# A change to a kernel

A Trainium2 kernel in raw Bass. Each change is traced through the code before it is run; then its result is given, and at the end why.

## The inputs

From the reference program:

~~~python
kernel_name = 'mk_xattn_ffn_d2_seqx_r4_43a457'
~~~

The reference program's inputs, by name, type and shape:

~~~text
x: float32 [16, 256, 256]
ctx_1024: float32 [16, 256, 256]
L0_xattn_igate_w: float32 [8, 768]
L0_xattn_igate_b: float32 [8]
L0_xattn_fgate_w: float32 [8, 768]
L0_xattn_fgate_b: float32 [8]
L0_xattn_ln_scale: float32 [256]
L0_ffn_gate_w: float32 [16, 256]
L0_ffn_Wg: float32 [16, 512, 256]
L0_ffn_Wu: float32 [16, 512, 256]
L0_ffn_Wd: float32 [16, 256, 512]
L0_ffn_Ws_g: float32 [512, 256]
L0_ffn_Ws_u: float32 [512, 256]
L0_ffn_Ws_d: float32 [256, 512]
L1_ffn_Wg: float32 [256, 8]
L1_ffn_bg: float32 [8]
L1_ffn_W1: float32 [8, 256, 1024]
L1_ffn_b1: float32 [8, 1024]
L1_ffn_W2: float32 [8, 1024, 256]
L1_ffn_b2: float32 [8, 256]
L1_ffn_gamma: float32 [256]
L1_ffn_beta: float32 [256]
~~~

## The kernel

This version passes the check below. Parts that the changes do not touch are left out, as marked.

~~~python
import numpy as np
import concourse.bass as bass
from concourse import mybir
from contextlib import ExitStack
FP = mybir.dt.float32
BF = mybir.dt.bfloat16
U32 = mybir.dt.uint32
I32 = mybir.dt.int32
FR = mybir.dt.float32r
ALU = mybir.AluOpType
ACT = mybir.ActivationFunctionType
AX = mybir.AxisListType
B, S, D, NH = 16, 256, 256, 8
N = B * S
E0, F0, CAP = 16, 512, 32
E1, H1 = 8, 1024
# ... lines 17 to 19 left out
EPS = 1e-5
# ... lines 21 to 23 left out
class Sig:
    def __init__(self, sem):
        self.sem, self.n, self.end, self.at = sem, 0, 0, {}
    def up(self, *key, by=1):
        self.n += by
        self.at[key] = self.n
        return self.sem, by
    def of(self, *key):
        if not self.end:
            return self.sem, 1
        return self.sem, self.at[key]
    def all(self):
        return self.sem, self.end or 1
# ... lines 37 to 50 left out
    def of(self, *use):
        return self.got.get(use, self.banks[0].t)
# ... lines 53 to 59 left out
def build(nc, A, out):
    ctx = ExitStack()
    with ctx:
        sigs = []
        def sig(name):
            s = Sig(ctx.enter_context(nc.semaphore(name)))
            sigs.append(s)
            return s
        def ring(name, n):
            return [sig(f"{name}{i}") for i in range(n)]
# ... lines 70 to 73 left out
        dACC = dram("dACC", [N, D])
# ... lines 75 to 87 left out
            def sb(self, name, shape, dt=FP):
                return self.st.enter_context(nc.sbuf_tensor(name, shape, dt))
            def ring(self, name, n, shape, dt=FP):
                return [self.sb(f"{name}{i}", shape, dt) for i in range(n)]
        def rows(b):
            return slice(256 * b, 256 * b + 256)
        def by_chunk(t):
            return t.rearrange("(c p) d -> p c d", p=128)
        def to_all(a, n):
            return a.rearrange("(a n) -> a n", a=1).to_broadcast([128, n])
        G = Mem()
        ctx.enter_context(G.st)
        ident = G.sb("ident", [128, 128])
        ones = G.sb("ones", [128, 256])
        hm4 = G.sb("hm4", [128, 4])
        tri = G.sb("tri", [128, 128])
        stri = G.sb("stri", [128, 128])
# ... lines 105 to 110 stand in the diff
        gw = M1.sb("gw", [128, 2, 4, 32])
        gb = M1.sb("gb", [128, 2])
        lns = M1.sb("lns", [128, D])
        rw = M1.sb("rw", [128, 2, E0])
# ... lines 115 to 280 left out
            def up(p, f, m):
                if p or f:
                    pe.wait_ge(*(a_ffn.of("gelu", *prev(p, f)) if m == 0 else v_ffn.of("gf", *prev(p, f))))
                if f == 0 and m == 0:
                    pe.wait_ge(*v_tail.of(2 * p + 1, "Hl"))
                    if p == 0:
                        pe.wait_ge(*v_w.of("ws", 2))
                n = 0
                for w, x in ((wsh, Hh), (wsh, Hl), (wsl, Hh)):
                    for k in range(2):
                        ins = pe.matmul(banks[4 + m].t[:, :], w[:, m, 512 * k + 128 * f:512 * k + 128 * f + 128],
                                        x[p % 2][:, k, :], start=n == 0, stop=n == 5)
                        n += 1
                ins.then_inc(*pe_ffn.up("up", p, f, m))
# ... lines 295 to 402 left out
        def dve_stage1(v):
# ... lines 404 to 422 left out
            def forget_1(g):
                v.wait_ge(*pe_prep.of("gate", g))
                if g == 0:
                    v.wait_ge(*small_ld.all())
                bank = misc.of("gate", g)
                v.tensor_scalar(r_z[:, :], bank[:, 256:512], gb[:, 1:2], None, ALU.add).then_inc(*v_prep.up("z0", g))
                v.tensor_scalar(r_ig[:, :], bank[:, 0:256], gb[:, 0:1], None, ALU.add).then_inc(*v_prep.up("rows", g))
# ... lines 430 to 527 left out
            def gate_up(p, f):
# ... lines 529 to 532 left out
                v.tensor_tensor(gf[:, :], gs[f % 2][:, :], banks[5].t[:, :], ALU.mult).then_inc(*v_ffn.up("gf", p, f))
            def add_down(p, tt):
                sum_down(v, p, tt)
            def route_max(r):
# ... lines 537 to 542 left out
                v.tensor_tensor(l3, l3, sm1[:, :].unsqueeze(2).to_broadcast([128, 16, E0]), ALU.subtract).then_inc(*v_rt.up("sub", r))
            def route_prob(r):
# ... lines 545 to 548 left out
                v.reciprocal(sm1[:, :], sm1[:, :]).then_inc(*v_rt.up("rec", r))
                v.wait_ge(*v_rt.of("rec", r))
                v.tensor_tensor(l3, l3, sm1[:, :].unsqueeze(2).to_broadcast([128, 16, E0]), ALU.mult).then_inc(*v_rt.up("prob", r))
# ... lines 552 to 583 left out
            def gate_weights():
                v.wait_ge(*gw_ld.all())
# ... lines 586 to 588 left out
            def other_weights():
                v.wait_ge(*rw_ld.all())
# ... lines 591 to 693 left out
        def act_stage1(a):
# ... lines 695 to 699 left out
            def forget_log(g):
# ... lines 701 to 703 left out
                a.activation(r_l[:, :], r_l[:, :], ACT.Ln, bias=ones[:, 0:1]).then_inc(*a_prep.up("ln", g))
            def forget_exp(g):
# ... lines 706 to 708 left out
                a.activation(r_wf[:, 128:256], r_nM[:, 128:256], ACT.Exp, bias=r_M[:, 127:128]).then_inc(*a_prep.up("wf", g))
            def cols_copy(g):
# ... lines 711 to 717 left out
                a.activation(cols[g % 2][:, 2:4, :], bank[:, 256:512].rearrange("p (i t) -> p i t", i=2), ACT.Identity,
                             scale=R32, bias=epsc[:, 0:1]).then_inc(*a_prep.up("cols", g, 0))
# ... lines 720 to 729 left out
            def decay(b, c):
# ... lines 731 to 738 left out
                for h in range(NH):
                    col = 32 * (b % 4) + h
                    ins = a.activation(Dm[b % 2][:, c, h, :], MB[b % 2][:, h, 128 * c:128 * c + 128], ACT.Exp,
                                       bias=cols[b // 4 % 2][:, c, col:col + 1])
# ... lines 743 to 778 left out
            for s in STEPS1:
# ... lines 780 to 819 left out
                else:
# ... lines 821 to 832 left out
                    if s == -3:
                        for m in range(3):
                            a.wait_ge(*ws_ld.all())
# ... lines 836 to 847 left out
                        q_copy(q)
        def pool_stage1(g):
            g.memset(ident[:, :], 0.0).then_inc(*const_g.up("id0"))
# ... lines 851 to 856 stand in the diff
                ins = g.memset(V[b][:, :, :, 32:33], 1.0)
            ins.then_inc(*const_g.up("V1"))
            g.wait_ge(*const_g.of("ones"))
# ... lines 860 to 870 left out
            def rsqrt(s, sig_, what, b):
                g.tensor_scalar(s[:, :, 9:10], s[:, :, 7:8], EPS, None, ALU.add).then_inc(*sig_.up(what + "+", b))
                g.wait_ge(*sig_.of(what + "+", b))
                g.tensor_tensor(s[:, :, 8:9], s[:, :, 9:10], mhalf[:, :].unsqueeze(1).to_broadcast([128, 2, 1]),
                                ALU.pow).then_inc(*sig_.up(what, b))
# ... lines 876 to 878 left out
            def weigh_v(b):
# ... lines 880 to 883 left out
                g.tensor_tensor(wV[b % 2][:, :, :], V[b % 2][:, 0, :, :],
                                cols[b // 4 % 2][:, 4, heads(b)].unsqueeze(2).to_broadcast([128, 8, 33]), ALU.mult).then_inc(*g_att.up("wV", b))
# ... lines 886 to 932 left out
        def sp_stage1(sp):
            def x_in(b):
                if b >= 4:
                    sp.wait_ge(*pe_prep.of("q", b - 4))
                sp.dma_start(xp[b % 4][:, :, :], by_chunk(A["x"][rows(b), :])).then_inc(*xp_ld[b % 4].up(b, by=16))
# ... lines 938 to 942 left out
            def ctx_in(b):
                if b >= 2:
                    sp.wait_ge(*pe_att.of("KV", b - 2))
                sp.dma_start(cb[b % 2][:, :, :], by_chunk(A["ctx"][rows(b), :])).then_inc(*cb_ld[b % 2].up(b, by=16))
            def residual_in(b):
                if b >= 2:
                    sp.wait_ge(*v_tail.of(b - 2, "x1"))
                sp.dma_start(xr[b % 2][:, :, :], by_chunk(A["x"][rows(b), :])).then_inc(*xr_ld[b % 2].up(b, by=16))
# ... lines 951 to 961 left out
            def h_out(b):
                sp.wait_ge(*v_tail.of(b, "Ht"))
                sp.dma_start(by_chunk(dH[rows(b), :]), Ht[b % 2][:, :, :]).then_inc(*H_st[b % 2].up(b, by=16))
# ... lines 965 to 978 left out
            def acc_out(p, tt):
                r0 = 512 * p + 128 * tt
                sp.wait_ge(*v_ffn.of("ys", p, tt))
                sp.dma_start(dACC[r0:r0 + 128, :], ys[tt][:, :]).then_inc(*acc_st[tt].up(p, by=16))
# ... lines 983 to 1017 left out
            for s in (*acc_st, *H_st):
                sp.wait_ge(*s.all())
# ... lines 1020 to 1039 left out
        w1_ld = sig("w1_loaded")
# ... lines 1041 to 1054 left out
            def up(x, f, m):
                bank = banks[2 * m + f % 2]
                was = bank.take(*((a_ex, "gelu", x, f) if m == 0 else (v_ex, "gf", x, f)))
                if was:
                    pe.wait_ge(*was)
                if f == 0:
                    pe.wait_ge(*v_ex.of("w", x, m))
                if f == 0 and m == 0:
                    pe.wait_ge(*v_ex.of("xl", x, 3))
                n = 0
                for a_, b_ in ((ewh, xeh), (ewl, xeh), (ewh, xel)):
                    for k in range(2):
                        ins = pe.matmul(bank.t[:, :], a_[m][x % 2][:, 512 * k + 128 * f:512 * k + 128 * f + 128],
                                        b_[x % 2][:, k, :], start=n == 0, stop=n == 5)
                        n += 1
                ins.then_inc(*pe_ex.up("up", x, f, m))
# ... lines 1071 to 1096 left out
        def dve_stage2(v):
# ... lines 1098 to 1106 left out
            def gate_up(x, f):
                v.wait_ge(*a_ex.of("gelu", x, f))
                v.wait_ge(*pe_ex.of("up", x, f, 1))
                v.tensor_tensor(egf[f % 2][:, :], eg[f % 2][:, :], banks[2 + f % 2].t[:, :], ALU.mult).then_inc(*v_ex.up("gf", x, f))
# ... lines 1111 to 1119 left out
            for x in range(E0):
# ... lines 1121 to 1130 left out
                if x == 3:
                    v.wait_ge(*sl_g.of("rows"))
                    v.tensor_scalar(sli[:, :], sli[:, :], TS - 1, None, ALU.bitwise_and).then_inc(*v_sl.up("in tile"))
                    v.wait_ge(*v_sl.of("in tile"))
                    v.tensor_scalar(slz[:, :, 1:2].bitcast(I32), sli[:, :].unsqueeze(2), N, None, ALU.add).then_inc(*v_sl.up("empty"))
# ... lines 1136 to 1182 left out
        def pool_stage2(g):
# ... lines 1184 to 1197 left out
            for s in H_st:
                g.wait_ge(*s.all())
            gather(0)
            gather(1)
            for x in range(E0 + 1):
                if x + 2 < E0:
                    gather(x + 2)
                if x == 1:
                    g.memset(slz[:, :, :], 0.0)
                    g.iota(sli[:, :], [[1, 8]], base=0, channel_multiplier=8).then_inc(*sl_g.up("rows"))
# ... lines 1208 to 1217 left out
        def sp_stage2(sp):
# ... lines 1219 to 1221 left out
            for x in range(E0):
# ... lines 1223 to 1225 left out
                if x == 5:
                    sp.wait_ge(*v_sl.of("empty"))
                    sp.dma_start(dSL.rearrange("(k p j) e -> p k (j e)", p=128, j=8),
                                 slz[:, :, :].rearrange("p j e -> p (j e)").unsqueeze(1).to_broadcast([128, SLROWS // 1024, 128])
                                 ).then_inc(*init_st.up("slots", by=16))
                if x % 2 == 0:
                    sp.dma_start(W1[:, x // 2, :, :], A["W1"][x // 2].rearrange("(k p) f -> p k f", p=128)).then_inc(*w1_ld.up(x, by=16))
# ... lines 1233 to 1235 left out
        FULL, PARTS = 2 * N // TS, E1 - 1
# ... lines 1237 to 1241 left out
                ORDER.append(FULL + t // 4 - 1)
        FIRST = ORDER.index(FULL)
        M6 = Mem()
# ... lines 1245 to 1252 stand in the diff
        rt3 = M4.ring("rt3", 2, [128, 4, 4, 8])
        c3T = M4.ring("c3T", 2, [128, 2, 512])
        mask3 = M4.sb("mask3", [128, 3, 128])
        w1r = M4.sb("w1r", [128, 2, E1])
        bgr = M4.sb("bgr", [128, E1])
        zer = M4.sb("zer", [128, 2, D])
        io8 = M4.sb("io8", [128, 8], I32)
        io8f = M4.sb("io8f", [128, 8])
        ti = M4.sb("ti", [128, FULL], I32)
        t256 = M4.sb("t256", [128, FULL])
        S3 = M4.ring("S3", 6, [128, 3, 128])
        sm3 = M4.ring("sm3", 2, [128, 2, 4, 16])
        en = M4.sb("en", [128, B // 2, 4, 2, 16])
        lg3 = M4.ring("lg3", 2, [128, 4, 8])
        v8 = M4.sb("v8", [128, 4, 8])
# ... lines 1268 to 1274 stand in the diff
        lo, hi, ov, key, own, val = (Q3[n // 4][:, n % 4, :].rearrange("p (t x) -> p t x", x=8) for n in range(6))
        code = M4.sb("code", [128, VISITS])
        codi = M4.sb("codi", [128, VISITS], I32)
        top = M4.sb("top", [128, FULL])
        picked = [zT[n][:, :, :].rearrange("p k (j t) -> p (k j) t", j=2) for n in range(2)]
        ln_ld, beta_st = sig("final_w_loaded"), sig("beta_added")
# ... lines 1281 to 1288 stand in the diff
        v_r3, c3_g = sig("dve_top2"), sig("pool_tables")
        sb3, qb3, tb3 = in_turn(banks[0:2]), in_turn(banks[2:4]), in_turn(banks[4:6])
        PAIRS = B // 2
        STEPS = range(PAIRS + 2)
        def at(j):
            return j if 0 <= j < PAIRS else None
        def chunks(b):
            return slice(2 * (b % 2), 2 * (b % 2) + 2)
        def pair_rows(j):
            return slice(512 * j, 512 * j + 512)
        def of_z(j):
            return sm3[j % 2][:, 0:2 if j >= 2 and at(j + 2) is not None else 1, :, :]
        def of_x(j):
            return sm3[j % 2][:, 1:2, :, :]
        def pe_stage3(pe):
            def own_scores(b):
                bank, was = sb3.take((b,), v_l1, "S", b)
# ... lines 1306 to 1315 left out
            def attend(b):
# ... lines 1317 to 1319 left out
                pe.wait_ge(*a_l1.of("Q", b))
                pe.wait_ge(*v_l1.of("S", b))
# ... lines 1322 to 1325 left out
            def z_transposed(b):
# ... lines 1327 to 1329 left out
                pe.wait_ge(*a_l1.of("z", b))
# ... lines 1331 to 1336 left out
            def logits(j):
# ... lines 1338 to 1340 left out
                if j == 0:
                    pe.wait_ge(*r3_ld.all())
                for c in range(4):
                    if c % 2 == 0:
                        pe.wait_ge(*a_l1.of("zT", 2 * j + c // 2))
# ... lines 1346 to 1378 left out
            pe.matmul(banks[6].t[:, 0:8], ones[:, 0:128], before[(PAIRS - 1) % 2][:, :, 4], start=True, stop=True).then_inc(*pe_l1.up("n"))
        def dve_stage3(v):
# ... lines 1381 to 1384 left out
            def mask_scores(b):
# ... lines 1386 to 1388 left out
                v.tensor_tensor(S3[b % 6][:, :, :], sb3.of(b)[:, 0:384].rearrange("p (m s) -> p m s", m=3),
                                mask3[:, :, :], ALU.mult).then_inc(*v_l1.up("S", b))
            def moments(s, t, to, j):
                for c in range(4):
                    ins = v.bn_stats(s[:, c, 0:6], t[:, c, :])
                ins.then_inc(*v_l1.up(to + "s", j))
                v.wait_ge(*v_l1.of(to + "s", j))
                for c in range(4):
                    ins = v.bn_aggr(s[:, c, 6:8], s[:, c, 0:6])
                ins.then_inc(*v_l1.up(to + "a", j))
            def x_eps(j):
                v.wait_ge(*v_l1.of("xa", j))
                s = of_x(j)
                v.tensor_scalar(s[:, :, :, 9:10], s[:, :, :, 7:8], EPS, None, ALU.add).then_inc(*v_l1.up("xv", j))
            def x_shift(j):
# ... lines 1404 to 1406 left out
                v.scalar_tensor_tensor(out=s[:, :, :, 10:11], in0=s[:, :, :, 6:7], scalar=-1.0, in1=s[:, :, :, 8:9],
                                       op0=ALU.mult, op1=ALU.mult).then_inc(*v_l1.up("xb", j))
            def z_eps(j):
                if j >= 2 and at(j + 2) is not None:
                    v.wait_ge(*v_l1.of("xa", j + 2))
                v.wait_ge(*v_l1.of("za", j))
                s = of_z(j)
                v.tensor_scalar(s[:, :, :, 9:10], s[:, :, :, 7:8], EPS, None, ALU.add).then_inc(*v_l1.up("zv", j))
            def z_shift(j):
# ... lines 1416 to 1418 left out
                    v.tensor_scalar(s[:, 1, :, 11:12], s[:, 1, :, 8:9], 1.0, None, ALU.add)
                v.scalar_tensor_tensor(out=s[:, :, :, 10:11], in0=s[:, :, :, 6:7], scalar=-1.0, in1=s[:, :, :, 8:9],
                                       op0=ALU.mult, op1=ALU.mult).then_inc(*v_l1.up("zb", j))
# ... lines 1422 to 1431 stand in the diff
            def z_stats(j):
# ... lines 1433 to 1439 stand in the diff
                                bgr[:, :].unsqueeze(1).to_broadcast([128, 4, 8]), ALU.add).then_inc(*v_l1.up("l", j))
            def fields(p):
                t = rt3[p % 2]
                return t[:, 0, :, :], t[:, 1:3, :, :], t[:, 3, :, :]
            def pick(p):
                i8f, oh, slot = fields(p)
                l = lg3[p % 2]
                v.wait_ge(*v_l1.of("l", p))
# ... lines 1448 to 1454 left out
                v.tensor_tensor(i8f[:, :, 2:3], v8[:, :, 1:2], v8[:, :, 0:1], ALU.subtract).then_inc(*v_r3.up(p, "gap"))
                v.wait_ge(*v_r3.of(p, "i8"))
                v.tensor_tensor(oh[:, :, :, :], i8[:, :, 0:2].rearrange("p c k -> p k c").unsqueeze(3).to_broadcast([128, 2, 4, 8]),
                                io8f[:, :].unsqueeze(1).unsqueeze(1).to_broadcast([128, 2, 4, 8]), ALU.is_equal).then_inc(*v_r3.up(p, "oh"))
# ... lines 1459 to 1462 left out
                v.tensor_tensor_scan(flat5(before[p % 2]), flat5(carry), flat5(firsts[p % 2]), 0.0, ALU.mult, ALU.add).then_inc(*v_r3.up(p, "before"))
            def flat5(t):
                return t[:, :, :].rearrange("p x c -> p (x c)")
            def slots(p):
# ... lines 1467 to 1469 left out
                v.wait_ge(*a_l1.of("he", p))
                v.tensor_scalar(i8f[:, :, 4:5], i8f[:, :, 3:4], 1.0, None, ALU.add).then_inc(*v_r3.up(p, "1+"))
                v.wait_ge(*pe_l1.of("r", p))
                v.scalar_tensor_tensor(out=slot, in0=io8f[:, :].unsqueeze(1).to_broadcast([128, 4, 8]), scalar=float(REG),
                                       in1=banks[7].t[:, 0:32].rearrange("p (x c) -> p c x", c=4),
                                       op0=ALU.mult, op1=ALU.add).then_inc(*v_r3.up(p, "place"))
                v.wait_ge(*v_r3.of(p, "1+"))
                v.reciprocal(en[:, p, :, 0, 0:1], i8f[:, :, 4:5]).then_inc(*v_r3.up(p, "w0"))
                v.wait_ge(*v_r3.of(p, "place"))
                v.tensor_tensor(oh[:, :, :, :], oh[:, :, :, :], slot.unsqueeze(1).to_broadcast([128, 2, 4, 8]),
                                ALU.mult).then_inc(*v_r3.up(p, "ohp"))
# ... lines 1481 to 1493 left out
            v.tensor_scalar(t256[:, :], ti[:, :], float(TS), None, ALU.mult).then_inc(*v_r3.up("tables"))
# ... lines 1495 to 1499 left out
            v.tensor_scalar(cn[:, 5, :], io8f[:, :], 65536.0 + REG, None, ALU.mult).then_inc(*v_r3.up("codes"))
            v.wait_ge(*v_r3.of("codes"))
            x_shift(1)
            for i in STEPS:
# ... lines 1504 to 1519 left out
                if at(i - 1) is not None:
                    if i == 1:
                        v.wait_ge(*r3_ld.all())
# ... lines 1523 to 1539 left out
            v.tensor_tensor_scan(cn[:, 1, :], ones[:, 0:8], cn[:, 2, :], 0.0, ALU.mult, ALU.add).then_inc(*v_r3.up("ends"))
# ... lines 1541 to 1550 left out
            v.scalar_tensor_tensor(out=key[:, :, :], in0=ov[:, :, :], scalar=8.0, in1=per_expert(4), op0=ALU.mult, op1=ALU.add).then_inc(*v_r3.up("key"))
# ... lines 1552 to 1559 left out
            v.tensor_tensor(hi[:, :, :], own[:, :, :], lo[:, :, :], ALU.mult).then_inc(*v_r3.up("own rows"))
            v.wait_ge(*v_r3.of("own rows"))
# ... lines 1562 to 1575 left out
            v.tensor_tensor_scan(lo[:, :, :].rearrange("p t x -> p (t x)"), ones[:, :], flat, 0.0, ALU.mult, ALU.add).then_inc(*v_r3.up("rank"))
            v.wait_ge(*v_r3.of("begin"))
            v.scalar_tensor_tensor(out=val[:, :, :], in0=val[:, :, :], scalar=-float(E1 * REG), in1=per_expert(5),
                                   op0=ALU.add, op1=ALU.add).then_inc(*v_r3.up("part row"))
            v.wait_ge(*v_r3.of("part row"))
            v.tensor_tensor(val[:, :, :], val[:, :, :], own[:, :, :], ALU.mult).then_inc(*v_r3.up("part rows"))
            v.wait_ge(*v_r3.of("part rows"))
            v.wait_ge(*v_r3.of("rank"))
            for j in range(PARTS):
                ins = v.scalar_tensor_tensor(out=picked[j // 4][:, j % 4, :], in0=lo[:, :, :].rearrange("p t x -> p (t x)"), scalar=float(j + 1),
                                             in1=val[:, :, :].rearrange("p t x -> p (t x)"), op0=ALU.is_equal, op1=ALU.mult)
# ... lines 1587 to 1591 left out
            v.tensor_scalar(code[:, FULL:VISITS], code[:, FULL:VISITS], float(E1 * REG), None, ALU.add).then_inc(*v_r3.up("part code"))
            decode(slice(FULL, VISITS), "part")
        def act_stage3(a):
            a.dma_start(w1r[:, :, :], A["L1g"].rearrange("(k p) e -> p k e", p=128)).then_inc(*r3_ld.up("w", by=16))
            a.dma_start(bgr[:, :], to_all(A["bg"], E1)).then_inc(*r3_ld.up("b", by=16))
            def normed(dst, kind, key, b):
# ... lines 1598 to 1604 stand in the diff
                j, t0 = b // 2, 256 * (b % 2)
                a.wait_ge(*pe_l1.of("T", b))
                if j >= 2 and b % 2 == 0:
                    a.wait_ge(*pe_l1.of("l", j - 2))
# ... lines 1609 to 1615 stand in the diff
                ins.then_inc(*a_l1.up("x+", b))
            def gap_exp(p):
                t = rt3[p % 2][:, 0, :, :]
                a.wait_ge(*v_r3.of(p, "gap"))
                a.activation(t[:, :, 3:4], t[:, :, 2:3], ACT.Exp).then_inc(*a_l1.up("he", p))
# ... lines 1621 to 1624 left out
            def z_normed(b):
                j = b // 2
                if j >= 3:
                    a.wait_ge(*z_st[j % 3].of(j - 3))
# ... lines 1629 to 1634 left out
            for i in STEPS:
# ... lines 1636 to 1649 left out
                if i == 2:
                    a.wait_ge(*c3_g.of("zer"))
                    for d_ in (dOUT, dZ):
                        a.dma_start(by_chunk(d_[N:N + TS, :]), zer[:, :, :]).then_inc(*pad_st.up("zer", by=16))
        def pool_stage3(g):
# ... lines 1655 to 1661 left out
            def rsqrt(s, what, j):
                g.wait_ge(*v_l1.of(what + "v", j))
                t = s.rearrange("p n c e -> p (n c) e")
                g.tensor_tensor(t[:, :, 8:9], t[:, :, 9:10], mhalf[:, :].unsqueeze(1).to_broadcast([128, t.shape[1], 1]),
                                ALU.pow).then_inc(*g_l1.up(what, j))
            def slots_out(p, c):
                if p == 0 and c == 0:
                    g.wait_ge(*init_st.all())
# ... lines 1670 to 1677 left out
            for i in range(PAIRS + 2):
# ... lines 1679 to 1687 left out
                    slots_out(i - 2, 3)
        def sp_stage3(sp):
            def ctxT_in(j):
                if j >= 2:
# ... lines 1692 to 1701 stand in the diff
            ctxT_in(1)
            for s in sc_st:
                sp.wait_ge(*s.all())
            x_in(0)
            x_in(1)
            ctxT_in(2)
            x_in(2)
            ctxT_in(3)
            x_in(3)
# ... lines 1711 to 1718 stand in the diff
                    for d_ in (dZ, dOUT):
# ... lines 1720 to 1726 stand in the diff
        w2r = M7.ring("w2r", 3, [128, 2048])
        xs = M7.ring("xs", 3, [128, 2, D])
        es = M7.ring("es", 6, [128, 2, 2])
        b1c = M7.ring("b1c", 6, [128, 8])
# ... lines 1731 to 1744 left out
        sy_st = sig("tile_y_added")
        pe_t, v_t, a_t = sig("pe_tile"), sig("dve_tile"), sig("act_tile")
        ab4 = in_turn(banks[1:4])
        UNITS = []
# ... lines 1749 to 1772 left out
            def up(i, half):
                n = UNIT[i, 1, half]
                vh, vl = (t[n % 3][:, :].rearrange("p (k f) -> p k f", k=2) for t in (wh, wl))
                for q_ in range(2):
                    bank, was = ab4.take((i, half, q_), a_t, "gelu", i, half, q_)
                    if was:
                        pe.wait_ge(*was)
                    if q_ == 0:
                        pe.wait_ge(*v_t.of("w", n))
                        if half == 0:
                            pe.wait_ge(*v_t.of("xl", i))
                    for c in range(2):
                        fs = slice(128 * (2 * q_ + c), 128 * (2 * q_ + c) + 128)
                        m = 0
                        for ww, xx in ((vh, xh), (vh, xl), (vl, xh)):
                            for k in range(2):
                                ins = pe.matmul(bank[:, TS * c:TS * c + width(i)], ww[:, k, fs], xx[i % 2][:, k, 0:width(i)], start=m == 0, stop=m == 5)
                                m += 1
                    ins.then_inc(*pe_t.up("up", i, half, q_))
# ... lines 1792 to 1818 left out
        def freed(n):
            i, kind, half = UNITS[n]
# ... lines 1821 to 1827 left out
        def dve_stage4(v):
# ... lines 1829 to 1834 left out
            def w_low(n):
                i, kind, half = UNITS[n]
# ... lines 1837 to 1839 left out
                if (kind, half) == (2, 1):
                    v.wait_ge(*w2_ld[i % 3].of(i))
                    v.tensor_copy(w_dst(wh[n % 3], kind), src).then_inc(*v_t.up("wh", n))
# ... lines 1843 to 1845 left out
                v.tensor_tensor(w_dst(wl[n % 3], kind), src, w_dst(wh[n % 3], kind), ALU.subtract).then_inc(*v_t.up("w", n))
# ... lines 1847 to 1854 left out
            for n, (i, kind, half) in enumerate(UNITS):
# ... lines 1856 to 1865 left out
                elif half == 1:
# ... lines 1867 to 1874 left out
                    v.tensor_scalar(y1[i % 2][:, tt, :], y1[i % 2][:, tt, :], es[i % 6][:, tt, 0:1], None, ALU.mult).then_inc(*v_t.up("yw", i))
        def act_stage4(a):
            regs = {}
            def expert(i):
                if i not in regs:
                    if i == FIRST:
                        a.wait_ge(*v_r3.of("part tiles"))
                    regs[i] = a.value_load(te[0:1, 0, ORDER[i]:ORDER[i] + 1], min_val=0, max_val=E1 - 1)
                    regs.pop(i - 2, None)
                return regs[i]
            def w_high(n):
                i, kind, half = UNITS[n]
                if (kind, half) != (2, 1):
                    if n >= 3:
                        a.wait_ge(*pe_t.of(*freed(n - 3)))
                    if kind == 2:
                        a.wait_ge(*w2_ld[i % 3].of(i))
                    src = w1_src(expert(i), half) if kind == 1 else w2_src(i, half)
                    a.copy(w_dst(wh[n % 3], kind), src).then_inc(*a_t.up("w", n))
            def x_high(i):
                a.wait_ge(*pe_t.of("x", i))
# ... lines 1896 to 1902 stand in the diff
            w_high(1)
            x_high(0)
            for n, (i, kind, half) in enumerate(UNITS):
                if n + 2 < len(UNITS):
                    w_high(n + 2)
                if kind == 1:
                    for q_ in range(2):
# ... lines 1910 to 1917 left out
                        for c in range(2):
                            cc = 4 * half + 2 * q_ + c
                            ins = a.activation(g_[:, c, 0:width(i)], ab4.of(i, half, q_)[:, TS * c:TS * c + width(i)], ACT.Gelu, bias=b1c[i % 6][:, cc:cc + 1])
# ... lines 1921 to 1927 left out
                elif half == 1 and width(i) == TS:
                    a.wait_ge(*v_t.of("y", i, 0))
                    a.activation(y1[i % 2][:, 0, :], y1[i % 2][:, 0, :], ACT.Copy, scale=es[i % 6][:, 0, 0:1]).then_inc(*a_t.up("yw", i))
        def pool_stage4(g):
# ... lines 1932 to 1939 left out
            g.wait_ge(*pad_st.all())
            for i in range(3):
                gather(i)
            for i in range(VISITS):
                if i + 3 < VISITS:
# ... lines 1945 to 1953 stand in the diff
                        g.wait_ge(*sy_st.of(i - 1))
                    g.indirect_dma_start(out=dOUT[:, :], out_offset=bass.IndirectOffsetOnAxis(ap=es[i % 6][:, tt, 1:2].bitcast(U32), axis=0),
                                         in_=y1[i % 2][:, tt, :], in_offset=None, compute_op=ALU.add).then_inc(*sy_st.up(i, by=16))
            g.wait_ge(*sy_st.all())
            g.wait_ge(*beta_st.all())
        def sp_stage4(sp):
            def entries(i):
                if i >= 6:
                    sp.wait_ge(*sy_st.of(i - 6))
                if i == FIRST:
                    sp.wait_ge(*v_r3.of("part tiles"))
                r = sp.value_load(te[0:1, 1, ORDER[i]:ORDER[i] + 1], min_val=0, max_val=E1 * REG)
                sp.dma_start(es[i % 6][:, 0:len(blocks(i)), :], dSL[bass.ds(r, width(i)), 0:2].rearrange("(c p) d -> p c d", p=128)).then_inc(*es_ld[i % 6].up(i, by=16))
            def biases(i):
                r = sp.value_load(te[0:1, 0, ORDER[i]:ORDER[i] + 1], min_val=0, max_val=E1 - 1)
# ... lines 1969 to 1973 left out
                sp.dma_start(b2c[i % 4][:, :], A["b2"][bass.ds(r, 1), :].to_broadcast([128, D])).then_inc(*b2_ld[i % 4].up(i, by=16))
            def second_w(i):
                r = sp.value_load(te[0:1, 0, ORDER[i]:ORDER[i] + 1], min_val=0, max_val=E1 - 1)
# ... lines 1977 to 1979 left out
            sp.wait_ge(*sx_st.all())
            sp.wait_ge(*v_r3.of("full tiles"))
            for i in range(VISITS + 3):
# ... lines 1983 to 1988 left out
                if i == 5:
                    sp.dma_start(gam[:, :], to_all(A["gamma"], D)).then_inc(*ln_ld.up("g", by=16))
                    sp.dma_start(bet[:, :], to_all(A["beta"], D)).then_inc(*ln_ld.up("b", by=16))
        M7.st.close()
        M8 = Mem()
# ... lines 1994 to 2005 stand in the diff
                v.wait_ge(*a_f.of("sum", j))
# ... lines 2007 to 2016 stand in the diff
                    ins = v.bn_stats(s[:, c, 0:6], zc[j][:, c, :])
                ins.then_inc(*v_f.up("s", j))
                v.wait_ge(*v_f.of("s", j))
# ... lines 2020 to 2051 stand in the diff
            def sums(j):
                for c in range(4):
                    if c % 2 == 0:
                        a.wait_ge(*fz_ld[2 * j + c // 2].of())
                    ins = a.activation(banks[c].t[:, 0:256], zc[j][:, c, :], ACT.Identity, accum_out=fsm[j][:, c, 12:13])
                ins.then_inc(*a_f.up("sum", j))
            def squares(j):
                a.wait_ge(*v_f.of("m", j))
# ... lines 2060 to 2102 stand in the diff
        M3.st.close()
        def tensor_program(pe):
            for stage in (pe_stage1, pe_stage2, pe_stage3, pe_stage4):
                stage(pe)
# ... lines 2107 to 2164 left out
~~~

## The check

Each version is built for the chip and then run in the instruction-level simulator with its race detector on. The run must end, and the outputs must be finite and agree with the reference within bounds. A version can fail by a data race, a semaphore race, a deadlock, NaN or inf, wrong values, a read of memory that it has not written, or a refusal by the build. The simulator fills memory that was never written with NaN and refuses most reads of bytes that still belong to an earlier tile. The race detector takes semaphore waits and drains, with what follows from them, as order. Queue order serves between TensorE's matmuls and transposes, except in the row-tile case below; on another engine it does not order a compute instruction's write after an earlier compute instruction's read, whatever the distance. It also counts as data races, when nothing orders them, two engines on one PSUM bank and 32-partition quadrant, reads included; two matmuls from different row tiles of one tiling mode into one bank and quadrant; and two Pool instructions in which different Q7 cores both read or both write the same 16 partitions, the cores being counted from each operand's start partition. A wait on an engine's compute instruction covers its earlier compute instructions. Most reads of SBUF or PSUM bytes last written under another tensor's name are refused, padding included.

## Change 1, to the kernel above

~~~diff
--- before.py
+++ after.py
@@ -105,6 +105,7 @@
         idxJ = G.sb("idxJ", [128, 4, E0], U32)
         wJ = G.sb("wJ", [128, 4, E0])
         mhalf = G.sb("mhalf", [128, 1])
+        epsb = G.sb("epsb", [128, 1])
         const_g = sig("const_pool")
         M1 = Mem()
         gw0 = M1.sb("gw0", [128, 2, 6, 8])
@@ -851,6 +852,7 @@
             g.memset(gb[:, :], 0.0)
             g.memset(gw[:, :, :, :], 0.0).then_inc(*const_g.up("gb0"))
             g.memset(ones[:, :], 1.0)
+            g.memset(epsb[:, :], EPS)
             g.memset(mhalf[:, :], -0.5).then_inc(*const_g.up("ones"))
             g.iota(pint[:, 0:1], [[0, 1]], base=0, channel_multiplier=1).then_inc(*const_g.up("pint"))
             for b in range(2):
@@ -1245,8 +1247,9 @@
         te = M6.sb("te", [128, 2, VISITS], I32)
         gam = M6.sb("gam", [128, D])
         bet = M6.sb("bet", [128, D])
+        x2 = M6.ring("x2", B // 2, [128, 4, D])
         M4 = Mem()
-        M4.sb("gap", [128, E1, 8, D])
+        M4.sb("gap", [128, 8, 4, D])
         firsts = M4.ring("firsts", 2, [128, 8, 5])
         before = M4.ring("before", 2, [128, 8, 5])
         carry = M4.sb("carry", [128, 8, 5])
@@ -1268,7 +1271,6 @@
         i8 = M4.sb("i8", [128, 4, 8], U32)
         po = M4.sb("po", [128, B // 2, 4, 2], U32)
         cn = M4.sb("cn", [128, 6, 8])
-        x2 = M4.ring("x2", 4, [128, 4, D])
         z3 = M4.ring("z3", 3, [128, 4, D])
         Q3 = M4.ring("Q3", 2, [128, 4, D])
         zT = M4.ring("zT", 2, [128, 2, 512])
@@ -1281,8 +1283,7 @@
         r3_ld, init_st, pad_st = sig("top2_w_loaded"), sig("slots_cleared"), sig("pads_cleared")
         sl_g, v_sl = sig("pool_empty_slots"), sig("dve_empty_slots")
         ct_ld = ring("ctxT_loaded", 2)
-        x2_ld = ring("x2_loaded", 4)
-        x3_st = ring("x3_stored", 4)
+        x2_ld = ring("x2_loaded", B // 2)
         z_st = ring("z_stored", 3)
         sx_st = sig("slots_written")
         pe_l1, v_l1, a_l1, g_l1 = sig("pe_linear"), sig("dve_linear"), sig("act_linear"), sig("pool_linear")
@@ -1422,10 +1423,10 @@
             def x_stats(j):
                 if j >= 2:
                     v.wait_ge(*a_l1.of("x+", 2 * j - 3))
-                v.wait_ge(*x2_ld[j % 4].of(j))
-                moments(sm3[j % 2][:, 1, :, :], x2[j % 4], "x", j)
+                v.wait_ge(*x2_ld[j].of(j))
+                moments(sm3[j % 2][:, 1, :, :], x2[j], "x", j)
             def add_attention(b):
-                x = x2[b // 2 % 4][:, chunks(b), :]
+                x = x2[b // 2][:, chunks(b), :]
                 v.wait_ge(*pe_l1.of("Q", b))
                 v.wait_ge(*a_l1.of("x+", b))
                 v.tensor_tensor(x, x, qb3.of(b)[:, :].rearrange("p (c d) -> p c d", c=2), ALU.add).then_inc(*v_l1.up("x3", b))
@@ -1433,7 +1434,7 @@
                 if j >= 2:
                     v.wait_ge(*a_l1.of("z", 2 * j - 3))
                 v.wait_ge(*v_l1.of("x3", 2 * j + 1))
-                moments(sm3[j % 2][:, 0, :, :], x2[j % 4], "z", j)
+                moments(sm3[j % 2][:, 0, :, :], x2[j], "z", j)
             def add_bias(j):
                 v.wait_ge(*pe_l1.of("l", j))
                 v.tensor_tensor(lg3[j % 2][:, :, :], banks[6].t[:, 0:32].rearrange("p (c x) -> p c x", c=4),
@@ -1598,7 +1599,7 @@
                 j = b // 2
                 a.wait_ge(*v_l1.of(*(("zb", j) if kind == 0 else ("xb", j) if j < 4 else ("zb", j - 2))))
                 for c in range(2 * (b % 2), 2 * (b % 2) + 2):
-                    ins = a.activation(dst[:, c, :], x2[j % 4][:, c, :], ACT.Identity, scale=sm3[j % 2][:, kind, c, 8:9],
+                    ins = a.activation(dst[:, c, :], x2[j][:, c, :], ACT.Identity, scale=sm3[j % 2][:, kind, c, 8:9],
                                        bias=sm3[j % 2][:, kind, c, 10:11])
                 ins.then_inc(*a_l1.up(key, b))
             def z_copy(b):
@@ -1609,7 +1610,7 @@
                 a.copy(zT[j % 2][:, :, t0:t0 + 256], tb3.of(b)[:, :].rearrange("p (k t) -> p k t", k=2)).then_inc(*a_l1.up("zT", b))
             def add_q(b):
                 j = b // 2
-                x, s = x2[j % 4], sm3[j % 2][:, 1, :, :]
+                x, s = x2[j], sm3[j % 2][:, 1, :, :]
                 a.wait_ge(*a_l1.of("Q", b))
                 for c in range(2 * (b % 2), 2 * (b % 2) + 2):
                     ins = a.activation(x[:, c, :], x[:, c, :], ACT.Identity, scale=s[:, c, 11:12], bias=s[:, c, 10:11])
@@ -1692,10 +1693,7 @@
                     sp.wait_ge(*pe_l1.of("S", 2 * j - 3))
                 sp.dma_start(c3T[j % 2][:, :, :], A["ctxT"][:, pair_rows(j)].rearrange("(k p) t -> p k t", p=128)).then_inc(*ct_ld[j % 2].up(j, by=16))
             def x_in(j):
-                if j >= 4:
-                    sp.wait_ge(*x3_st[j % 4].of(j - 4))
-                    sp.wait_ge(*a_l1.of("z", 2 * j - 7))
-                sp.dma_start(x2[j % 4][:, :, :], by_chunk(dACC[pair_rows(j), :])).then_inc(*x2_ld[j % 4].up(j, by=16))
+                sp.dma_start(x2[j][:, :, :], by_chunk(dACC[pair_rows(j), :])).then_inc(*x2_ld[j].up(j, by=16))
             sp.wait_ge(*pe_ex.of("x", E0 - 1, 3))
             sp.wait_ge(*pe_ex.of("up", E0 - 2, 3, 1))
             ctxT_in(0)
@@ -1711,8 +1709,6 @@
             ctxT_in(4)
             for i in STEPS:
                 if at(i) is not None:
-                    sp.wait_ge(*v_l1.of("x3", 2 * i + 1))
-                    sp.dma_start(by_chunk(out[pair_rows(i), :]), x2[i % 4][:, :, :]).then_inc(*x3_st[i % 4].up(i, by=16))
                     if i and at(i + 4) is not None:
                         ctxT_in(i + 4)
                     sp.wait_ge(*a_l1.of("z", 2 * i + 1))
@@ -1720,7 +1716,7 @@
                         sp.dma_start(by_chunk(d_[pair_rows(i), :]), z3[i % 3][:, :, :]).then_inc(*z_st[i % 3].up(i, by=16))
                 if at(i + 4) is not None:
                     x_in(i + 4)
-            for s in (*x3_st, *z_st):
+            for s in z_st:
                 sp.wait_ge(*s.all())
         M4.st.close()
         M7 = Mem()
@@ -1896,7 +1892,7 @@
                 if i >= 2:
                     a.wait_ge(*pe_t.of("up", i - 2, 1, 1))
                 a.copy(xh[i % 2][:, :, 0:width(i)], banks[0].t[:, :].rearrange("p (k t) -> p k t", k=2)[:, :, 0:width(i)]).then_inc(*a_t.up("xh", i))
-            for s in (w1_ld, pad_st, *x3_st, *z_st):
+            for s in (w1_ld, pad_st, *z_st):
                 a.wait_ge(*s.all())
             a.wait_ge(*v_r3.of("full tiles"))
             w_high(0)
@@ -1945,9 +1941,10 @@
                     gather(i + 3)
                 if i == 4:
                     g.wait_ge(*ln_ld.all())
-                if 0 <= i - 4 < B:
-                    g.dma_start(by_chunk(out[rows(i - 4), :]), bet[:, :].unsqueeze(1).to_broadcast([128, 2, D]), accum_op=ALU.add
-                                ).then_inc(*beta_st.up(i - 4, by=16))
+                    g.wait_ge(*a_l1.of("z", B - 1))
+                if 0 <= i - 4 < PAIRS:
+                    g.tensor_tensor(x2[i - 4][:, :, :], x2[i - 4][:, :, :], bet[:, :].unsqueeze(1).to_broadcast([128, 4, D]),
+                                    ALU.add).then_inc(*beta_st.up(i - 4))
                 for tt in reversed(blocks(i)):
                     g.wait_ge(*(v_t if tt == blocks(i)[-1] else a_t).of("yw", i))
                     if i and tt == blocks(i)[-1]:
@@ -1994,12 +1991,13 @@
         fsm = M8.ring("fsm", PAIRS, [128, 4, 16])
         zc = M8.ring("zc", PAIRS, [128, 4, D])
         nc_ = M8.ring("nc", 4, [128, 4, D])
-        xc = M8.ring("xc", 3, [128, 4, D])
-        ADDED = 2 * (PAIRS - 3)
         BY_ACT = (3, 6)
-        fz_ld, fx_ld = ring("moe_loaded", B), ring("x3_loaded", 3)
-        out_ad, out_st = ring("out_added", 8), sig("out_stored")
+        fz_ld = ring("moe_loaded", B)
+        out_st = ring("out_stored", 8)
         v_f, a_f, g_f = sig("dve_final"), sig("act_final"), sig("pool_final")
+        def free_nc(eng, b):
+            if b >= 8:
+                eng.wait_ge(*out_st[b % 8].of(b - 8))
         def dve_stage5(v):
             def negative_mean(j):
                 s = fsm[j]
@@ -2007,10 +2005,6 @@
                 v.tensor_scalar(s[:, :, 11:12], s[:, :, 12:13], -1.0 / D, None, ALU.mult).then_inc(*v_f.up("m", j))
             def stats(j):
                 s = fsm[j]
-                if j in BY_ACT:
-                    v.wait_ge(*a_f.of("squares", j))
-                    v.tensor_scalar(s[:, :, 9:10], s[:, :, 13:14], 1.0 / D, EPS, ALU.mult, ALU.add).then_inc(*v_f.up("v", j))
-                    return
                 for c in range(4):
                     if c % 2 == 0:
                         v.wait_ge(*fz_ld[2 * j + c // 2].of())
@@ -2020,32 +2014,46 @@
                 for c in range(4):
                     ins = v.bn_aggr(s[:, c, 6:8], s[:, c, 0:6])
                 ins.then_inc(*v_f.up("a", j))
-                v.wait_ge(*v_f.of("a", j))
-                v.tensor_scalar(s[:, :, 9:10], s[:, :, 7:8], EPS, None, ALU.add).then_inc(*v_f.up("v", j))
             def shift(j):
                 s = fsm[j]
-                v.wait_ge(*g_f.of("r", j))
-                mean, sign = (s[:, :, 11:12], 1.0) if j in BY_ACT else (s[:, :, 6:7], -1.0)
-                v.scalar_tensor_tensor(out=s[:, :, 10:11], in0=mean, scalar=sign, in1=s[:, :, 8:9],
-                                       op0=ALU.mult, op1=ALU.mult).then_inc(*v_f.up("b", j))
-            def scale(b):
+                v.wait_ge(*a_f.of("d", j))
+                v.reciprocal(s[:, :, 8:9], s[:, :, 9:10]).then_inc(*v_f.up("r", j))
+                if j not in BY_ACT:
+                    v.wait_ge(*v_f.of("r", j))
+                    v.scalar_tensor_tensor(out=s[:, :, 10:11], in0=s[:, :, 6:7], scalar=-1.0, in1=s[:, :, 8:9],
+                                           op0=ALU.mult, op1=ALU.mult).then_inc(*v_f.up("b", j))
+            def weigh(b):
                 n = nc_[b // 2 % 4][:, chunks(b), :]
                 v.wait_ge(*a_f.of("n", b))
                 v.tensor_tensor(n, n, gam[:, :].unsqueeze(1).to_broadcast([128, 2, D]), ALU.mult).then_inc(*v_f.up("g", b))
-                if b >= ADDED:
-                    v.wait_ge(*v_f.of("g", b))
-                    v.wait_ge(*fx_ld[(b - ADDED) // 2].all())
-                    v.tensor_tensor(n, n, xc[(b - ADDED) // 2][:, chunks(b), :], ALU.add).then_inc(*v_f.up("y", b))
+            def whole(j):
+                s, n = fsm[j], nc_[j % 4]
+                free_nc(v, 2 * j)
+                free_nc(v, 2 * j + 1)
+                for c in range(4):
+                    ins = v.scalar_tensor_tensor(out=n[:, c, :], in0=zc[j][:, c, :], scalar=s[:, c, 11:12], in1=gam[:, :],
+                                                 op0=ALU.add, op1=ALU.mult)
+                ins.then_inc(*v_f.up("centred", j))
+                v.wait_ge(*v_f.of("centred", j))
+                v.wait_ge(*v_f.of("r", j))
+                v.wait_ge(*beta_st.all())
+                for c in range(4):
+                    ins = v.scalar_tensor_tensor(out=n[:, c, :], in0=n[:, c, :], scalar=s[:, c, 8:9], in1=x2[j][:, c, :],
+                                                 op0=ALU.mult, op1=ALU.add)
+                    if c % 2:
+                        ins.then_inc(*v_f.up("y", 2 * j + c // 2))
             for j in range(PAIRS + 1):
-                if j < PAIRS:
+                if j < PAIRS and j not in BY_ACT:
                     stats(j)
                 if j == 1:
                     v.wait_ge(*ln_ld.all())
-                if j:
-                    scale(2 * j - 2)
-                    scale(2 * j - 1)
+                if j and j - 1 not in BY_ACT:
+                    weigh(2 * j - 2)
+                    weigh(2 * j - 1)
                 if j < PAIRS:
                     shift(j)
+                if j in BY_ACT:
+                    whole(j)
                 if j + 2 in BY_ACT:
                     negative_mean(j + 2)
         def act_stage5(a):
@@ -2060,43 +2068,47 @@
                 for c in range(4):
                     ins = a.activation(banks[c].t[:, 0:256], zc[j][:, c, :], ACT.Square, bias=fsm[j][:, c, 11:12], accum_out=fsm[j][:, c, 13:14])
                 ins.then_inc(*a_f.up("squares", j))
+            def deviation(j):
+                s = fsm[j]
+                if j in BY_ACT:
+                    a.wait_ge(*a_f.of("squares", j))
+                    a.activation(s[:, :, 9:10], s[:, :, 13:14], ACT.Sqrt, scale=1.0 / D, bias=epsb[:, 0:1]).then_inc(*a_f.up("d", j))
+                else:
+                    a.wait_ge(*v_f.of("a", j))
+                    a.activation(s[:, :, 9:10], s[:, :, 7:8], ACT.Sqrt, bias=epsb[:, 0:1]).then_inc(*a_f.up("d", j))
+            deviation(0)
             for j in range(PAIRS):
                 s = fsm[j]
-                a.wait_ge(*v_f.of("b", j))
-                for c in range(4):
-                    b = 2 * j + c // 2
-                    if c % 2 == 0 and j >= 4:
-                        a.wait_ge(*out_ad[b % 8].of(b - 8))
-                    ins = a.activation(nc_[j % 4][:, c, :], zc[j][:, c, :], ACT.Identity, scale=s[:, c, 8:9], bias=s[:, c, 10:11])
-                    if c % 2:
-                        ins.then_inc(*a_f.up("n", b))
+                if j not in BY_ACT:
+                    a.wait_ge(*v_f.of("b", j))
+                    for c in range(4):
+                        b = 2 * j + c // 2
+                        if c % 2 == 0:
+                            free_nc(a, b)
+                        ins = a.activation(nc_[j % 4][:, c, :], zc[j][:, c, :], ACT.Identity, scale=s[:, c, 8:9], bias=s[:, c, 10:11])
+                        if c % 2:
+                            ins.then_inc(*a_f.up("n", b))
+                if j + 1 < PAIRS and j + 1 not in BY_ACT:
+                    deviation(j + 1)
                 if j + 3 in BY_ACT:
                     sums(j + 3)
                 if j + 2 in BY_ACT:
                     squares(j + 2)
+                    deviation(j + 2)
         def pool_stage5(g):
-            def add(b):
-                g.wait_ge(*v_f.of("g", b))
-                g.dma_start(by_chunk(out[rows(b), :]), nc_[b // 2 % 4][:, chunks(b), :], accum_op=ALU.add
-                            ).then_inc(*out_ad[b % 8].up(b, by=16))
-            for j in range(PAIRS):
-                s = fsm[j]
-                g.wait_ge(*v_f.of("v", j))
-                g.tensor_tensor(s[:, :, 8:9], s[:, :, 9:10], mhalf[:, :].unsqueeze(1).to_broadcast([128, 4, 1]), ALU.pow).then_inc(*g_f.up("r", j))
-                if 0 < j <= ADDED // 2:
-                    add(2 * j - 2)
-                    add(2 * j - 1)
+            for b in range(B):
+                if b // 2 not in BY_ACT:
+                    n = nc_[b // 2 % 4][:, chunks(b), :]
+                    g.wait_ge(*v_f.of("g", b))
+                    g.tensor_tensor(n, n, x2[b // 2][:, chunks(b), :], ALU.add).then_inc(*g_f.up("y", b))
         def sp_stage5(sp):
             sp.wait_ge(*sy_st.all())
             for b in range(B):
                 sp.dma_start(zc[b // 2][:, chunks(b), :], by_chunk(dOUT[rows(b), :])).then_inc(*fz_ld[b].up(by=16))
-            sp.wait_ge(*beta_st.all())
-            for b in range(ADDED, B):
-                sp.dma_start(xc[(b - ADDED) // 2][:, chunks(b), :], by_chunk(out[rows(b), :])).then_inc(*fx_ld[(b - ADDED) // 2].up(b, by=16))
-            for b in range(ADDED, B):
-                sp.wait_ge(*v_f.of("y", b))
-                sp.dma_start(by_chunk(out[rows(b), :]), nc_[b // 2 % 4][:, chunks(b), :]).then_inc(*out_st.up(b, by=16))
-            for s in (*out_ad, out_st):
+            for b in range(B):
+                sp.wait_ge(*(v_f if b // 2 in BY_ACT else g_f).of("y", b))
+                sp.dma_start(by_chunk(out[rows(b), :]), nc_[b // 2 % 4][:, chunks(b), :]).then_inc(*out_st[b % 8].up(b, by=16))
+            for s in out_st:
                 sp.wait_ge(*s.all())
         M8.st.close()
         M6.st.close()
~~~

### Trace

1. Diff inventory, in order.
- G gains `epsb` [128,1].
- Pool memsets `epsb` before the `"ones"` increment.
- `x2` moves from M4 (4 slots) to M6 (8 slots), and `gap` halves.
- `x2_ld` becomes 8 semaphores and `x3_st` goes.
- `x_stats`, `add_attention`, `z_stats`, `normed` and `add_q` index `x2[j]`.
- `x_in` loses two waits. The SP loop loses the `"x3"` wait and the store to `out`.
- SP's stage end and ACT's stage 4 lose the `x3_st` waits.
- Pool's beta DMA becomes `tensor_tensor` on `x2`, with `beta_st` by 1.
- M8 loses `xc`, and `out_st` becomes 8 semaphores.
- Stage 5 on DVE, ACT, Pool and SP is rewritten: Sqrt and reciprocal, `whole` for pairs 3 and 6, and one store per b.

2. Addresses. One x2 slot is 4*256*4 = 4096 bytes per partition, so eight take 32768. The old gap is 8*8*256*4 = 65536 and the new one is 32768. `firsts` therefore keeps its offset, apart from the few bytes of `epsb`. After `cn`, the tensors `z3`, `Q3`, `zT`, `code`, `codi` and `top` move down 16384. Stage 3 needs 16 KiB less. M7 and M8 start 32 KiB higher, and M8 sheds 12 KiB. M7's total is left out, so no stage 4 sum can be formed.

3. Does x2 overwrite a live stage 2 buffer? `x_in(0)` stands after `for s in sc_st: sp.wait_ge(*s.all())`, so the last scatters have landed. They follow the last expert's results. The shifted `z3` is filled from `x2[j]` after its statistics, hence after that load. `Q3` and `zT` come after it as well, and `code` comes at the tail. The place of `slz` is left out, so nothing is concluded about it.

4. Does M7 overwrite M4 data that is still live? M7 begins with w2r 24 KiB, xs 6 KiB, es 96 B and b1c 192 B, about 30.3 KiB, which lies inside the 32 KiB gap. Later M7 tensors now overlay M4 from `firsts` up. ACT starts after `z_st` and `v_r3.of("full tiles")`, and SP after `sx_st` and the same mark. The step pipeline is over by then, but DVE's part-tile tail still uses `cn`, `Q3` and `zT`. From M7's base, `cn` lies near 60.6 KiB, `Q3` near 72.8 and `zT` near 80.8. Only ACT's first `wh` and `xh` writes can precede DVE's stage 4 work. Their offsets are in the left-out lines, so this stays an open risk without a shown collision.

5. Stage 3 waits that were removed. `x_in(j)` for j=4..7 now writes a fresh slot, so `a_l1 z` and `x3_st` have nothing to guard. Did the `"x3", 2i+1` wait protect `ctxT_in(i+4)`? That call overwrites the c3T slot of pair i+2, while the removed wait concerned pair i. The call keeps its own wait on `"S", 2*j-3` = S(2i+5), the last score of pair i+2. The z stores still wait on `"z", 2i+1`.

6. Beta on Pool. At i=4 it waits for `ln_ld.all()` and `a_l1.of("z", B - 1)`, that is z 15. z 15 follows `zb` 7, which follows the z statistics and x3 15. ACT's own x2 reads end with z 15, so the in-place write to all eight slots is ordered. Trips i=4..11 write x2[0..7], one each, and `beta_st` ends at 8. VISITS = 32+7 = 39 covers them. Operands are SBUF fp32, which Pool may use. SP's gamma/beta load at its i=5 stays where it was.

7. `epsb`. The memset precedes `mhalf`'s increment on Pool, and a wait on that covers it. ACT reads `epsb` only in stage 5, after DVE's `"a"`, which follows Pool's scatters through `fz_ld` and SP's `sy_st` wait. Pool's own program waits on const `"ones"` before those scatters, so the order is transitive.

8. Stage 5, first trips, looking for a cycle.
- DVE 0: stats 0, then shift 0 waits d0. ACT: deviation 0 waits a0 and gives d0.
- ACT j=0: waits b0, writes n0 and n1, deviation 1 waits a1, then sums(3).
- DVE 1: stats 1 comes before weigh 0,1, so a1 is available. Shift 1 takes d1, and negative_mean(3) takes sum 3.
- ACT j=1: b1, n2 and n3, deviation 2 (a2 from DVE 2's start), squares(3) takes m3, deviation(3).

9. Middle trips.
- DVE 3: weigh 4,5, shift 3 on d3, `whole(3)` into nc_[3]; `free_nc` of 6 and 7 adds no wait.
- ACT j=3: deviation 4 waits a4, then sums(6). DVE 4: stats 4 first, then shift 4, then negative_mean(6) on sum 6.
- ACT j=4: `free_nc` 8 waits for store 0, fed by Pool y0 after weigh 0. Then n8 and n9, deviation 5, squares(6), deviation(6).
- DVE 6: `whole(6)` uses nc_[2] and waits for stores 4 and 5, which need Pool y4 and y5 from weigh at DVE 3. No cycle appears.

10. Last trips. ACT j=6 does only deviation 7, on a7 from DVE 7. DVE 7 skips weigh 12,13, and shift 7 takes d7. ACT j=7 waits for stores 6 and 7, fed by `v_f y` from whole(3). DVE 8 weighs 14 and 15. Pool skips 6, 7, 12 and 13, and SP selects `v_f` for exactly those.

11. Same-engine hazards. `whole` reads column 11: m3 reaches it through ACT's wait on m3 and DVE's on d3. It reads `zc[3]` through ACT's `fz_ld` wait in `sums`. Column 8 has `v_f.of("r", j)`, the rewrite of n has `"centred"`, and x2 has `beta_st.all()`. In `shift`, r is waited before b. Pool's reads of its own x2 writes follow `g.wait_ge(*beta_st.all())` at stage 4's end. The PSUM scratch of squares(3) is complete before sums(6), because deviation(3) waits on it.

12. Values. Ordinary pairs give (z-mean)/sqrt(var+eps)*gamma, then plus x3+beta. `whole` gives (z-mean)*gamma*r + x2, the same result. ACT's Sqrt with scale 1/D and bias eps matches the mean of centred squares. The Trainium skill's ScalarE page advises reciprocal together with Sqrt and puts measured sqrt error at tens of ULP over [1,2), which is small here. Chunks 0..3 of a pair are rows 512j+128c, the same in zc and x2.

13. `out_st[b % 8]` carries b and b+8. Store b+8 needs nc content written after the wait for store b, so the increments cannot mix. The semaphore count falls.

14. Weighing. No fault is shown. The riskiest new access is the lifted M7 over M4's tail tables, for which "full tiles" closes the pipeline part only. The long-lived x2 is closed by `a_l1.of("z", B - 1)` and `beta_st.all()`. The forecast is a pass, with an overlay race as the remaining danger.

Verdict before the run: it passes the check (chance of passing: 76 in 100).

### Result

The version passed the check. It also gave the right result on a Trainium2 chip.

## Why change 1 passed

A near version failed with a data race:

~~~text
RaceCondition: Single-core race (core 0)
READ(x20) without proper synchronization with prior op WRITE(x20) which is Pool instruction #432, but this READ is only synchronized with Pool instructions through #387.
Prior Instruction I-19329 :  PL TensorTensor wait:S[act_linear]>=69 out=[dt.float32@x20_set:[[1024, 128], [1, 1024]]] in=[dt.float32@x20_set:[[1024, 128], [1, 1024]], dt.float32@bet_set:[[256, 128], [0, 4], [1, 256]]] op=AluOpType.add  update:S[beta_added]++1
[cut]
~~~

From that version to this one:

~~~diff
--- before.py
+++ after.py
@@ -1953,4 +1953,5 @@
                                          in_=y1[i % 2][:, tt, :], in_offset=None, compute_op=ALU.add).then_inc(*sy_st.up(i, by=16))
             g.wait_ge(*sy_st.all())
+            g.wait_ge(*beta_st.all())
         def sp_stage4(sp):
             def entries(i):
~~~

`x2` now lives in M6, so all eight pairs survive to stage 5. Pool adds beta in place with `g.tensor_tensor(x2[i - 4]...)`, and `pool_stage5` later reads the same tiles in `g.tensor_tensor(n, n, x2[b // 2]...)`. The easiest break is between these two on one engine. For b=0 to 5, `g.wait_ge(*v_f.of("g", b))` does not cover the beta writes. The line that does is `g.wait_ge(*beta_st.all())` after the `sy_st` wait at the end of `pool_stage4`. It formerly awaited the beta DMAs and now awaits eight compute increments.

The near version lacks just that line. Its message names the beta write of `x20`, Pool instruction #432, and says the read was synchronized with Pool only through #387. The reader is not printed. It is likely Pool's own add for b=0, since `whole` on DVE reads only pairs 3 and 6 and has its own `beta_st` wait.

The deciding rule comes from the message: a Pool write needs a synchronized completion before the later read. The GPSIMD page warns of stale bytes when a different core wrote them. Here both `x2` operands start at partition 0, so each core would reread its own partitions, and harm on a chip is unclear (near version on chip: not run). On the other side, `g.wait_ge(*a_l1.of("z", B - 1))` orders the beta writes after stage 3's uses.

The trace in hindsight. The forecast was right. Step 11 decided it: it names `g.wait_ge(*beta_st.all())` as the order for Pool's reads of its own x2 writes.

Step 4 is false in "Only ACT's first `wh` and `xh` writes can precede DVE's stage 4 work": SP also starts stage 4 loads after `v_r3.of("full tiles")`, into `es`, which is in M7, and into `b2c`, whose declaration is left out. Its "`cn` lies near 60.6 KiB, `Q3` near 72.8 and `zT` near 80.8" recounts from the printed shapes to 60.4, 72.6 and 80.6.

Step 4's overlay doubt and step 3's on `slz` rested on left-out lines; the pass shows that the checker found no race or stale read there. It also settles the stage 4 space left open in step 2. Step 6's VISITS = 39 rests on a left-out definition.

To carry over. When a DMA is replaced by a Pool compute instruction that updates a tile in place, check that a wait that covers its completion, or for Pool's own readers an explicit drain, stands before every later reader, Pool's own included.
